# Moving the reciprocal-root refinement of the second layer norm from VectorE to GpSimd, with its new hand-offs

A Trainium2 kernel in raw Bass, reviewed for correctness before it was run.

## The reference

~~~python
import numpy as np
import jax
import jax.numpy as jnp
def _softmax(x, axis=-1):
    return jax.nn.softmax(x, axis=axis)
def _gelu(x):
    return jax.nn.gelu(x, approximate=True)
def _silu(x):
    return jax.nn.silu(x)
def _sigmoid(x):
    return jax.nn.sigmoid(x)
def _layernorm(x, axis=-1, eps=1e-05):
    m = jnp.mean(x, axis=axis, keepdims=True)
    v = jnp.var(x, axis=axis, keepdims=True)
    return (x - m) / jnp.sqrt(v + eps)
def _scatter_add(tgt, idx, src, axis=0):
    return tgt.at[idx].add(src)
def _segment_sum(src, seg, n):
    return jax.ops.segment_sum(src, seg, n)
kernel_name = 'mk_decoder_postln_d1_seqx_r2_44c2c3'
def setup_inputs(seed: int=0):
    np.random.seed(seed)
    _w = jnp.asarray
    def _rec_inputs():
        import jax
        import jax.numpy as jnp
        _rk = jax.random.key(seed)
        x = -0.0002928 + 1 * jax.random.normal(jax.random.fold_in(_rk, 1), (2, 1024, 512), jnp.float32)
        _lenS = 1024 - jax.random.randint(jax.random.fold_in(_rk, 7), (2,), 0, max(1, 1024 // 4) + 1, jnp.int32)
        _lenS2 = 2048 - jax.random.randint(jax.random.fold_in(_rk, 8), (2,), 0, max(1, 2048 // 4) + 1, jnp.int32)
        _ctx_1024P = jax.random.normal(jax.random.fold_in(_rk, 11), (2, 16, 512), jnp.float32)
        _ctx_1024c = jax.random.dirichlet(jax.random.fold_in(_rk, 511), 0.3 * jnp.ones((16,), jnp.float32), (2, 2048))
        _ctx_1024t = jnp.einsum('bsk,bkd->bsd', _ctx_1024c, _ctx_1024P)
        _ctx_1024t = _ctx_1024t * jax.lax.rsqrt(jnp.mean(jnp.square(_ctx_1024t)) + 1e-12) * 0.953939
        ctx_1024 = -1.39393e-06 + 0.999914 * (_ctx_1024t + 0.3 * jax.random.normal(jax.random.fold_in(_rk, 611), (2, 2048, 512), jnp.float32))
        return (x, ctx_1024)
    x, ctx_1024 = _rec_inputs()
    def _L0_attn_setup():
        import jax, jax.numpy as jnp
        import numpy as np
        B, T, C = (4, 2048, 512)
        H = 16
        D = C // H
        W_SCALE = 0.02
        key = jax.random.key(seed)
        ks = jax.random.split(key, 9)
        inp = {'x': jax.random.normal(ks[0], (B, T, C), dtype=jnp.float32)}
        for i, nm in enumerate(['q', 'k', 'v', 'o']):
            inp[f'W{nm}'] = jax.random.normal(ks[1 + i], (C, C), dtype=jnp.float32) * W_SCALE
            inp[f'b{nm}'] = jnp.zeros((C,), dtype=jnp.float32)
        return inp
    _L0_attn_all = _L0_attn_setup()
    _L0_attn_in = {k: v for k, v in _L0_attn_all.items() if k in ('Wq', 'bq', 'Wk', 'bk', 'Wv', 'bv', 'Wo', 'bo')}
    del _L0_attn_all
    def _L0_xattn_setup():
        import jax, jax.numpy as jnp
        import numpy as np
        DIM = 512
        HEADS = 16
        HEAD_DIM = DIM // HEADS
        SCALE = HEAD_DIM ** (-0.5)
        key = jax.random.key(seed)
        ks = jax.random.split(key, 7)
        b, n = (2, 1024)
        x1 = jax.random.normal(ks[0], (b, n, DIM), dtype=jnp.float32)
        x2 = jax.random.normal(ks[1], (b, n, DIM), dtype=jnp.float32)
        s = DIM ** (-0.5)
        wq = jax.random.normal(ks[2], (DIM, DIM), dtype=jnp.float32) * s
        wk = jax.random.normal(ks[3], (DIM, DIM), dtype=jnp.float32) * s
        wv = jax.random.normal(ks[4], (DIM, DIM), dtype=jnp.float32) * s
        wo = jax.random.normal(ks[5], (DIM, DIM), dtype=jnp.float32) * s
        bo = jax.random.normal(ks[6], (DIM,), dtype=jnp.float32) * 0.01
        return {'x1': x1, 'x2': x2, 'wq': wq, 'wk': wk, 'wv': wv, 'wo': wo, 'bo': bo}
    _L0_xattn_all = _L0_xattn_setup()
    _L0_xattn_in = {k: v for k, v in _L0_xattn_all.items() if k in ('wq', 'wk', 'wv', 'wo', 'bo')}
    del _L0_xattn_all
    def _L0_ffn_setup():
        import math
        import jax, jax.numpy as jnp
        import numpy as np
        E = 8
        K = 2
        CF = 1.25
        D = 512
        F = 1024
        B, S = (4, 1024)
        key = jax.random.key(seed)
        ks = jax.random.split(key, 8)
        sd = 1.0 / math.sqrt(D)
        sf = 1.0 / math.sqrt(F)
        return {'x': jax.random.normal(ks[0], (B, S, D), jnp.float32), 'router_w': jax.random.normal(ks[1], (D, E), jnp.float32) * sd, 'router_b': jnp.zeros((E,), jnp.float32), 'w1': jax.random.normal(ks[2], (E, D, F), jnp.float32) * sd, 'b1': jax.random.normal(ks[3], (E, F), jnp.float32) * 0.01, 'w2': jax.random.normal(ks[4], (E, F, D), jnp.float32) * sf, 'b2': jax.random.normal(ks[5], (E, D), jnp.float32) * 0.01}
    _L0_ffn_all = _L0_ffn_setup()
    _L0_ffn_in = {k: v for k, v in _L0_ffn_all.items() if k in ('router_w', 'router_b', 'w1', 'b1', 'w2', 'b2')}
    del _L0_ffn_all
    return {'x': x, 'ctx_1024': ctx_1024, 'L0_attn_Wq': _L0_attn_in['Wq'], 'L0_attn_bq': _L0_attn_in['bq'], 'L0_attn_Wk': _L0_attn_in['Wk'], 'L0_attn_bk': _L0_attn_in['bk'], 'L0_attn_Wv': _L0_attn_in['Wv'], 'L0_attn_bv': _L0_attn_in['bv'], 'L0_attn_Wo': _L0_attn_in['Wo'], 'L0_attn_bo': _L0_attn_in['bo'], 'L0_xattn_wq': _L0_xattn_in['wq'], 'L0_xattn_wk': _L0_xattn_in['wk'], 'L0_xattn_wv': _L0_xattn_in['wv'], 'L0_xattn_wo': _L0_xattn_in['wo'], 'L0_xattn_bo': _L0_xattn_in['bo'], 'L0_ffn_router_w': _L0_ffn_in['router_w'], 'L0_ffn_router_b': _L0_ffn_in['router_b'], 'L0_ffn_w1': _L0_ffn_in['w1'], 'L0_ffn_b1': _L0_ffn_in['b1'], 'L0_ffn_w2': _L0_ffn_in['w2'], 'L0_ffn_b2': _L0_ffn_in['b2']}
def reference(x, ctx_1024, L0_attn_Wq, L0_attn_bq, L0_attn_Wk, L0_attn_bk, L0_attn_Wv, L0_attn_bv, L0_attn_Wo, L0_attn_bo, L0_xattn_wq, L0_xattn_wk, L0_xattn_wv, L0_xattn_wo, L0_xattn_bo, L0_ffn_router_w, L0_ffn_router_b, L0_ffn_w1, L0_ffn_b1, L0_ffn_w2, L0_ffn_b2):
    import jax
    import jax.numpy as jnp
    def _L0_attn_ref(x, Wq, bq, Wk, bk, Wv, bv, Wo, bo):
        import jax, jax.numpy as jnp
        import numpy as np
        B, T, C = (4, 2048, 512)
        H = 16
        D = C // H
        W_SCALE = 0.02
        Bx, Tx, Cx = x.shape
        q = (x @ Wq.T + bq).reshape(Bx, Tx, H, D)
        k = (x @ Wk.T + bk).reshape(Bx, Tx, H, D)
        v = (x @ Wv.T + bv).reshape(Bx, Tx, H, D)
        q = jax.nn.elu(q) + 1.0
        k = jax.nn.elu(k) + 1.0
        kv = jnp.einsum('bthd,bthe->bhde', k, v)
        denom = jnp.einsum('bthd,bhd->bth', q, k.sum(axis=1))
        num = jnp.einsum('bthd,bhde->bthe', q, kv)
        out = num / jnp.clip(denom, 1e-06, None)[..., None]
        out = out.reshape(Bx, Tx, Cx)
        return out @ Wo.T + bo
    def _L0_xattn_ref(x1, x2, wq, wk, wv, wo, bo):
        import jax, jax.numpy as jnp
        import numpy as np
        DIM = 512
        HEADS = 16
        HEAD_DIM = DIM // HEADS
        SCALE = HEAD_DIM ** (-0.5)
        b, n, _ = x1.shape
        m = x2.shape[1]
        q = (x1 @ wq.T).reshape(b, n, HEADS, HEAD_DIM).transpose(0, 2, 1, 3)
        k = (x2 @ wk.T).reshape(b, m, HEADS, HEAD_DIM).transpose(0, 2, 1, 3)
        v = (x2 @ wv.T).reshape(b, m, HEADS, HEAD_DIM).transpose(0, 2, 1, 3)
        dots = jnp.einsum('bhnd,bhmd->bhnm', q, k) * SCALE
        attn = jax.nn.softmax(dots, axis=-1)
        out = jnp.einsum('bhnm,bhmd->bhnd', attn, v)
        out = out.transpose(0, 2, 1, 3).reshape(b, n, DIM)
        return out @ wo.T + bo
    def _L0_ffn_ref(x, router_w, router_b, w1, b1, w2, b2):
        import math
        import jax, jax.numpy as jnp
        import numpy as np
        E = 8
        K = 2
        CF = 1.25
        D = 512
        F = 1024
        B, S = (4, 1024)
        b, s, d = x.shape
        xf = x.reshape(-1, d)
        T = b * s
        A = T * K
        cap = max(1, int(math.ceil(CF * A / E)))
        logits = xf @ router_w + router_b
        probs = jax.nn.softmax(logits, axis=-1)
        topk_p, topk_i = jax.lax.top_k(probs, K)
        topk_p = topk_p / jnp.clip(topk_p.sum(-1, keepdims=True), 1e-09)
        a_tok = jnp.repeat(jnp.arange(T), K)
        a_exp = topk_i.reshape(-1)
        a_w = topk_p.reshape(-1)
        order = jnp.argsort(a_exp)
        se, st, sw = (a_exp[order], a_tok[order], a_w[order])
        counts = jnp.bincount(se, length=E)
        starts = jnp.cumsum(counts) - counts
        rank = jnp.arange(A) - starts[se]
        keep = rank < cap
        slot = jnp.where(keep, se * cap + rank, E * cap)
        buf = jnp.zeros((E * cap + 1, d), x.dtype).at[slot].set(xf[st])
        buf = buf[:-1].reshape(E, cap, d)
        h = jax.nn.gelu(jnp.einsum('ecd,edf->ecf', buf, w1) + b1[:, None, :], approximate=False)
        eo = jnp.einsum('ecf,efd->ecd', h, w2) + b2[:, None, :]
        eo_flat = jnp.concatenate([eo.reshape(E * cap, d), jnp.zeros((1, d), x.dtype)], axis=0)
        w = jnp.where(keep, sw, 0.0)[:, None]
        out = jnp.zeros_like(xf).at[st].add(eo_flat[slot] * w)
        return out.reshape(b, s, d)
    x = _layernorm(x + _L0_attn_ref(x, L0_attn_Wq, L0_attn_bq, L0_attn_Wk, L0_attn_bk, L0_attn_Wv, L0_attn_bv, L0_attn_Wo, L0_attn_bo), axis=-1)
    x = _layernorm(x + _L0_xattn_ref(x, ctx_1024, L0_xattn_wq, L0_xattn_wk, L0_xattn_wv, L0_xattn_wo, L0_xattn_bo), axis=-1)
    x = _layernorm(x + _L0_ffn_ref(x, L0_ffn_router_w, L0_ffn_router_b, L0_ffn_w1, L0_ffn_b1, L0_ffn_w2, L0_ffn_b2), axis=-1)
    return x
_drawn_inputs = setup_inputs
def setup_inputs(seed=0):
    import zlib
    import numpy as np
    out = dict(_drawn_inputs(seed))
    spreads = {'L0_attn_bq': (0.0, 0.8),
     'L0_attn_bk': (0.0, 0.8),
     'L0_attn_bv': (0.0, 0.1),
     'L0_attn_bo': (0.0, 0.1),
     'L0_ffn_router_b': (0.0, 0.1)}
    factors = {'L0_attn_Wq': 8.0, 'L0_attn_Wk': 5.138, 'L0_ffn_b1': 8.0, 'L0_ffn_b2': 8.0}
    for name, (base, spread) in spreads.items():
        noise = np.random.default_rng([zlib.crc32(name.encode()), seed]).standard_normal(out[name].shape)
        drawn = base * np.exp(spread * noise) if base else spread * noise
        out[name] = jnp.asarray(drawn.astype(out[name].dtype))
    for name, factor in factors.items():
        out[name] = (out[name] * factor).astype(out[name].dtype)
    return out
~~~

## The kernel before

This version passed the check below.

Parts that the change does not touch are left out, as marked.

~~~python
import itertools
import numpy as np
from contextlib import ExitStack
import concourse.bass as bass
from concourse import mybir
F32 = mybir.dt.float32
F32R = mybir.dt.float32r
I32 = mybir.dt.int32
U32 = mybir.dt.uint32
ALU = mybir.AluOpType
ACT = mybir.ActivationFunctionType
AX = mybir.AxisListType
P = 128
B, T, M, D = 2, 1024, 2048, 512
H, DH = 16, 32
HG = P // DH
NG = H // HG
NC = D // P
NT = T // P
NTOK = B * T
MT = M // P
HALF = 512
NH = T // HALF
HT = NT // NH
MCH = M // HALF
E, F, TOPK = 8, 1024, 2
NF = F // P
CAP = -(-5 * NTOK * TOPK // (4 * E))
NS = CAP // P
SLOTS = E * CAP
COLS = E * NS
FAR = 8192
SCALE = float(DH) ** -0.5
EPS = 1e-5
STK = 3 * DH
SHIFT = 2
RSQRT_MAGIC = 0x5F3759DF
HALF_MAGIC = RSQRT_MAGIC - 0x400000 - 2 ** 31
PASSES = 3
PIECE = HALF // 8
PIECES = HALF // PIECE
SHARE = P // PIECE
SHIFT_BLOCKS = 2
VQ = 4
PLACES = 3
MAXIMA_AHEAD = 32
BLOCK = 6 * ("max", "score") + ("score", "max", "score", "max")
WITH_PE, WITHOUT_PE, AT_END = "with TensorE", "without TensorE", "at the end of a block"
EARLY, LATE, WHOLE = "early", "late", "whole"
VT = MT // VQ
HC = CAP // 2
NUM, DEN = 6, 7
EO = 3
TILES_Y = 2
FOUR = 4
LAST_BEFORE_PLAIN = {(2 * NG - 1, 2)}
LATER_FOURS = {(8, 0), (8, 1), (10, 1), (13, 0), (13, 1)}
PARTS = 3
PIECES_Y = B * NT // TILES_Y
HALF_Y = B * NT // 2
IDLE = {"logits": 14, "ranks": 13, "table": 21, "turn_xe": 2}
WARM = 10
STATS_AT = {2: (0,), 3: (1,), 4: (2, 3), 5: (4, 5), 6: (6, 7)}
FINISH_BANKS = (6, 7, 4, 5, 0)
BY_VECTOR, BY_TENSOR = (2, 3), (0, 1)
# ... lines 66 to 101 left out
def program(nc, t):
    ctx = ExitStack()
    with ctx:
        def signal(name, by=1):
            return Signal(Semaphore(ctx.enter_context(nc.semaphore(name))), by)
        def signals(name, n, by=1):
            return [signal(f"{name}{i}", by) for i in range(n)]
        def signals_on(name, n):
            on = Semaphore(ctx.enter_context(nc.semaphore(name)))
            return [Signal(on) for _ in range(n)]
        def sb(name, shape, dt=F32):
            return ctx.enter_context(nc.sbuf_tensor(name, shape, dt))
        q_parts = nc.dram_tensor("q_parts", (B, NG, 2, P, T), F32).ap()
        k_parts = nc.dram_tensor("k_parts", (B, NG, 2, P, M), F32).ap()
        v_rows = nc.dram_tensor("v_rows", (B, NG, P, MT, P), F32).ap()
        zero_row_parts = nc.dram_tensor("zero_row_parts", (SHIFT, M), F32).ap()
        one_row_parts = nc.dram_tensor("one_row_parts", (SHIFT, M), F32).ap()
        x1_rows = nc.dram_tensor("x1_rows", (NTOK, D), F32).ap()
        x2_rows = nc.dram_tensor("x2_rows", (NTOK + P, D), F32).ap()
        y_rows = nc.dram_tensor("y_rows", (NTOK + P, D), F32).ap()
        x1_logit_parts = nc.dram_tensor("x1_logit_parts", (B, NH, P, HALF), F32).ap()
        pairs = [ctx.enter_context(nc.psum_tensor(f"banks{2 * i}", [P, 2, HALF], F32)) for i in range(4)]
# ... lines 124 to 136 left out
        stats = sb("stats", [P, 6])
        mean_var = sb("mean_var", [P, NT, 2])
        stats4 = sb("stats4", [P, B * NT // 4, 6])
        neg_shift = sb("neg_shift", [P, NT])
        rs_a, rs_b, rs_y = (sb(f"rsqrt_{n}", [P, NT]) for n in ("a", "b", "y"))
        max4 = sb("max4", [P, NT, HG, MCH])
        top = sb("top", [P, NT, HG])
        max_parts = sb("max_parts", [P, 2, SHIFT, HG, HT])
        TAIL_BYTES = 50624
# ... lines 146 to 169 left out
        slot, weight = put("slot", [P, TOPK, HT]), put("weight", [P, TOPK, HT])
        slot_i, slot_row, slot_col = (put(f"slot_{n}", [P, TOPK, HT], I32) for n in ("i", "row", "col"))
        top8 = put("top8", [P, HT, 8])
        idx8 = put("idx8", [P, HT, 8], U32)
# ... lines 174 to 177 left out
        earlier = put("earlier", [P, P])
        lane_no, col_no = put("lane_no", [P, P], I32), put("col_no", [P, COLS], I32)
        bxo_cols, router_scaled = put("bxo_cols", [P, NC]), put("router_scaled", [P, NC, E])
        table = put("table", [P, 2, COLS])
# ... lines 182 to 258 left out
        LAST = len(turns) - 1
        HALF_TURN = MT // 2
# ... lines 261 to 297 left out
        part_hi, part_lo = signal("part_hi"), signal("part_lo")
        ctx_v_summed, ctx_v_copied = signal("ctx_v_summed"), signal("ctx_v_copied")
        k_in = [signals(f"k_in{i}_", MCH, 16) for i in range(2)]
        q_in = signals("q_in", PLACES, 16)
        v_in = signals("v_in", VQ, 16)
        shift_in = signals("shift_in", PLACES, 32)
        ones_in, xwo_in, y_in = signals("ones_in", 2, 64), signal("xwo_in", 4 * 16), signals("y_in", NH, 16)
        parts_in = signal("parts_in", 16)
        max_scored, max_taken = signal("max_scored"), signal("max_taken")
        top_taken, inverted = signals_on("tops_inverses", 2)
        top_hi, shift_copied = signals_on("shift_parts", 2)
        shift_turned = signal("shift_turned")
        scored, exp_done = signal("scored"), signal("exp_done")
        num_summed, num_copied = signal("num_summed"), signal("num_copied")
        pair_added, divided, top_lo = signals_on("pool_done", 3)
        fours_added = signals("fours_added", FOUR, 16)
        last_pair_added = signal("last_pair_added")
        den_summed, den_copied = signal("den_summed"), signal("den_copied")
        counts_zero, router_ready, folded = signals_on("fold_done", 3)
        fold_in = signal("fold_in", 2 * 16)
        folds_summed, folds_turned = signals_on("folds_summed", 2)
        fold_copied, parts_copied = signal("fold_copied"), signal("parts_copied")
        xo_summed, xo_added = signal("xo_summed"), signal("xo_added")
        shift_ready, x2_done = signal("shift_ready"), signal("x2_done")
        router_exp = signal("router_exp")
        parts_summed, logits_summed, ranks_summed, table_summed = signals_on("router_summed", 4)
        logits_done, logits_shifted, chosen_ready, before_ready, ranks_taken, hot_ready, table_added = \
            signals_on("routing_done", 7)
        before_moved = signal("before_moved")
        x2_out = signals("x2_out", NH, 32)
        w1_in, w2_in, b2_in = signal("w1_in", 16), signal("w2_in", 16), signals("b2_in", 2, 16)
        b1_in = signal("b1_in", 16)
        tok_ready = signal("tok_ready")
        xg_in = signals("xg_in", NS, 16)
        xe_turned, xe_split_hi, xe_split = signal("xe_turned"), signal("xe_split_hi"), signal("xe_split")
        w1_split_hi, w2_split_hi = signals_on("experts_hi", 2)
        w1_split, w2_split = signals_on("experts_split", 2)
        up_summed, hid_done = signal("up_summed"), signal("hid_done")
        hid_split_hi, hid_split = signal("hid_split_hi"), signal("hid_split")
        down_summed, slot_out = signal("down_summed"), signal("slot_out", 16)
        eo_biased, eo_ready, slot_ready = signals_on("eo_done", 3)
        y_added = signal("y_added", 16)
        yf_in = signals("yf_in", PIECES_Y, 16)
        final_stats, final_root = signal("final_stats"), signal("final_root")
        final_act = signal("final_act")
        out_done = signal("out_done", 16)
        dve_step, pool_step = (ctx.enter_context(nc.semaphore(n)) for n in ("dve_step", "pool_step"))
        signals_of = {
# ... lines 346 to 377 left out
            "load_fold": lambda: (fold_in,),
            "load_xwo": lambda: (xwo_in,),
            "zero_counts": lambda: (counts_zero,),
            "fold": lambda: (folds_summed, fold_copied, router_ready),
            "fold_turn": lambda: (folds_turned, folded),
            "max": lambda t, mc, k, j: (max_scored, max_taken),
            "shift_high": lambda t: (top_taken, top_hi),
            "shift_low": lambda t: (top_lo,),
            "shift": lambda t: (shift_turned, shift_copied),
            "load_shift": lambda t: (shift_in[t % PLACES],),
            "score": lambda t, s, j: (scored, exp_done),
            "num": lambda t, s: (num_summed,),
            "copy_num": lambda t: (num_copied,),
            "add_pair": lambda t, s: (last_pair_added,),
            "add_head": lambda t, s, j: (pair_added,),
            "add_four": lambda t, s: (fours_added[four_of(t, s)],),
            "den": lambda t, s: (den_summed,),
            "copy_num_tile": lambda t, k: (num_copied,),
            "copy_den": lambda t: (den_copied,),
            "invert": lambda t, q: (inverted,),
            "divide": lambda t, k: (divided,),
            "fetch_rows": lambda b, h: (y_in[h],),
            "rows": lambda b, h, k, part: (xo_summed, xo_added),
            "row_shift": lambda b, h: (shift_ready,),
            "x2": lambda b, h, k: (x2_done,),
            "store_x2": lambda b, h: (x2_out[h],),
            "fetch_parts": lambda b, h: (parts_in,),
            "parts": lambda b, h: (parts_summed, parts_copied),
            "logits": lambda b, h: (logits_summed, logits_done),
            "route_top": lambda b, h: (logits_shifted,),
            "route_exp": lambda b, h: (router_exp,),
            "route_counts": lambda b, h: (chosen_ready,) if (b, h) == (B - 1, NH - 1) else (chosen_ready, before_ready),
            "route_slots": lambda b, h: () if (b, h) == (B - 1, NH - 1) else (before_moved,),
            "ranks": lambda b, h: (ranks_summed, ranks_taken),
            "hot": lambda b, h, k: (hot_ready,),
            "table": lambda b, h: (table_summed, table_added),
            "fetch_w1": lambda e: (w1_in,),
            "fetch_w2": lambda e: (w2_in,),
            "fetch_b1": lambda: (b1_in,),
            "fetch_b2": lambda e: (b2_in[e % 2],),
            "tokens": lambda: (tok_ready,),
            "gather": lambda e, i: (xg_in[i],),
            "turn_xe": lambda e, i: (xe_turned, xe_split_hi, xe_split),
            "split_w1": lambda e, c: (w1_split_hi, w1_split),
            "split_w2": lambda e, f: (w2_split_hi, w2_split),
            "up": lambda e, f: (up_summed, hid_done, hid_split_hi, hid_split),
            "down": lambda e, i: (down_summed, eo_biased, eo_ready, y_added),
# ... lines 425 to 428 left out
            "final_stats": lambda q: (final_stats,),
            "final_root": lambda half: (final_root,),
            "final_act": lambda q: (final_act, out_done),
        }
# ... lines 433 to 440 left out
        SHARED = ("xq", "x1_logits", "ctx_k")
# ... lines 442 to 466 left out
        def emptied(unit):
            if unit[0] == "rows" and unit[-1] == LATE and unit[3] in BY_TENSOR:
                return x2_done[unit[1:-1]]
            return emptied_by[unit[0]][unit if unit[0] in SHARED else unit[1:]]
        def together(main, beside, beside_units, first, last):
            done = 0
            for i, _ in enumerate(main):
                while done < min(beside_units, beside_units * (i + 1 - first) // (last - first)):
                    next(beside, None)
                    done += 1
# ... lines 477 to 526 left out
        SUM_UNITS = NH * (2 * HT + NG + 1)
        def attention_rows(b):
            def stage(n):
# ... lines 530 to 533 left out
                if n < NT:
                    for pair in range(NG // 2):
                        do("heads", b, n, pair, ring=side_bank)
            def turn_x1(h, first):
                for k in (first, first + 1):
                    do("turn_x1", b, h, k, ring=side_bank)
            for n in range(HT + 2):
# ... lines 541 to 572 left out
        ROW_UNITS = NT + 2 + NG - 1 + 2 + NG
# ... lines 574 to 592 left out
        CONTEXT_UNITS = MCH * 4 * NG
        next_score_bank, next_s_bank = Ring(0, 1, 2), Ring(3, 4, 5)
        MAX_UNITS = MCH * HT * HG
# ... lines 596 to 653 left out
        def rows_of(b, h):
# ... lines 655 to 659 left out
            yield WITHOUT_PE
            do("row_root", b, h)
            yield WITHOUT_PE
            do("row_shift", b, h)
# ... lines 664 to 915 left out
        do("parts", b, h)
        do("row_root", b, h)
        do("row_shift", b, h)
        for k in range(HT // 2):
# ... lines 920 to 933 left out
        do("table", b, h, ring=next_s_bank)
        gates["tail"] = [x.now() for x in (divided, xo_summed, xo_added, x2_done, parts_copied, logits_done, logits_summed,
                                           router_exp, ranks_taken, table_added, table_summed, *x2_out)]
        do("tokens")
# ... lines 938 to 962 left out
        for e in range(E):
# ... lines 964 to 977 left out
            if last:
                do("final_root", 0)
                do("final_root", 1)
                for q in range(PIECES_Y):
                    do("final_act", q)
# ... lines 983 to 1033 left out
        def piece_y(q):
            first = q * TILES_Y % HALF_Y
            return yf_halves[q * TILES_Y // HALF_Y][:, first:first + TILES_Y, :]
        all_out_rows = t["out"].rearrange("b s d -> (b s) d")
        def out_rows(q):
# ... lines 1039 to 1363 left out
        def _(_eng):
# ... lines 1365 to 1454 left out
            def tile_statistics(row, n):
                step.settle(V.bn_stats(stats[:, :], row))
                step.settle(V.bn_aggr(mean_var[:, n, :], stats[:, :]))
            def turn_heads(b, n):
                dve.wait_ge(*att_t_hi[b, n])
                V.tensor_tensor(att_t[1][:, :, :].rearrange("p g n -> p (g n)"), bank(bank_of["turn_heads", b, n]),
                                att_t[0][:, :, :].bitcast(F32).rearrange("p g n -> p (g n)"), ALU.subtract) \
                    .then_inc(att_t_done.sem, 1)
            def project(b, n):
                row = x_nat[n // HT][:, n % HT, :]
                dve.wait_ge(*projected[b, n])
                dve.wait_ge(*x_biased[b, n // HT])
                V.tensor_tensor(row, bank(bank_of["project", b, n]), row, ALU.add).then_inc(row_added.sem, 1)
                dve.wait_ge(*row_added[b, n])
                tile_statistics(row, n % HT)
            def root_step(a, b, y):
                step.settle(V.tensor_tensor(b, y, y, ALU.mult))
                step.settle(V.tensor_tensor(b, b, a, ALU.mult))
                step.settle(V.scalar_tensor_tensor(y, b, 1.5, y, ALU.subtract, ALU.mult))
            def root_begun(n, first=0):
                cols = slice(first, first + n)
                var, a, b, y = mean_var[:, cols, 1], rs_a[:, cols], rs_b[:, cols], rs_y[:, cols]
                step.settle(V.tensor_scalar(a, var, EPS, 0.5, ALU.add, ALU.mult))
                step.settle(V.tensor_scalar(y.bitcast(I32), a.bitcast(I32), 1, None, ALU.logical_shift_right))
                step.settle(V.tensor_scalar(y.bitcast(I32), y.bitcast(I32), -1.0, float(HALF_MAGIC),
                                            ALU.mult, ALU.add))
                root_step(a, b, y)
            def root_ended(n, first=0):
                cols = slice(first, first + n)
                for _ in range(2):
                    root_step(rs_a[:, cols], rs_b[:, cols], rs_y[:, cols])
            def rsqrt_of_variances(n, first=0):
                root_begun(n, first)
                root_ended(n, first)
            def norm1(b, h):
                rsqrt_of_variances(HT)
                for k in range(HT):
                    done = V.tensor_scalar(x_nat[h][:, k, :], x_nat[h][:, k, :], mean_var[:, k, 0:1], rs_y[:, k:k + 1],
                                           ALU.subtract, ALU.mult)
                done.then_inc(x1_done.sem, 1)
            def split_part(stage, *key):
                unit = (stage, *key)
                hi, lo = out_parts[part_slot[unit]]
                dve.wait_ge(*part_hi[unit])
                V.tensor_tensor(lo[:, :], bank(bank_of[unit]), hi[:, :].bitcast(F32), ALU.subtract) \
                    .then_inc(part_lo.sem, 1)
            def turn_x1(b, h, k):
                if b:
                    dve.wait_ge(*x1_t_hi[b, h, k])
                    V.tensor_tensor(x1_parts[1][:, :, tile_of(k)],
                                    bank(bank_of["turn_x1", b, h, k]).rearrange("p (c n) -> p c n", c=NC),
                                    x1_parts[0][:, :, tile_of(k)].bitcast(F32), ALU.subtract).then_inc(x1_t_done.sem, 1)
            def take_max(t, mc, k, j):
                dve.wait_ge(*max_scored[t, mc, k, j])
                V.reduce_max(max4[:, tiles_of(t), :, :][:, k, j, mc:mc + 1], bank(bank_of["max", t, mc, k, j]), AX.X) \
                    .then_inc(max_taken.sem, 1)
# ... lines 1511 to 1542 left out
            def rows(b, h, k, part):
                row = y_nat[:, k, :]
                dve.wait_ge(*xo_summed[b, h, k, part])
                if part == LATE:
                    got = bank(bank_of["rows", b, h, k, LATE])
                    if k == BY_VECTOR[0]:
                        dve.wait_ge(*x2_done[b, h - 1, HT - 1])
                    if k in BY_VECTOR:
                        step.settle(V.tensor_tensor(row, got, row, ALU.add))
                    done = V.bn_stats(stats4[:, k, :], row if k in BY_VECTOR else got)
                    done.then_inc(xo_added.sem, 1)
                    if k == BY_TENSOR[-1]:
                        dve.wait_ge(*xo_added[b, h, k, LATE])
                        for n in range(HT):
                            done = V.bn_aggr(mean_var[:, n, :], stats4[:, n, :])
                        step.settle(done)
                    return
                dve.wait_ge(*y_in[h][b, h])
                V.tensor_tensor(row, bank(bank_of["rows", b, h, k, part]), row, ALU.add).then_inc(xo_added.sem, 1)
                if part != EARLY:
                    if k == 0 and (b or h):
                        dve.wait_ge(*x2_done[b, h - 1, HT - 1] if h else x2_done[b - 1, NH - 1, HT - 1])
                    dve.wait_ge(*xo_added[b, h, k, part])
                    tile_statistics(row, k)
            def parts(b, h):
                if (b, h) != (B - 1, NH - 1):
                    dve.wait_ge(*parts_summed[b, h])
                    dve.wait_ge(*parts_in[b, h])
                    V.tensor_tensor(log_parts[:, :], bank(bank_of["parts", b, h]), log_parts[:, :], ALU.add) \
                        .then_inc(parts_copied.sem, 1)
            def row_root(b, h):
                root_begun(HT)
            def row_shift(b, h):
                root_ended(HT)
                V.scalar_tensor_tensor(neg_shift[:, 0:HT], mean_var[:, 0:HT, 0], -1.0, rs_y[:, 0:HT],
                                       ALU.mult, ALU.mult).then_inc(shift_ready.sem, 1)
            def per_tile(x):
                return x.unsqueeze(2).to_broadcast([P, HT, E])
            def logits(b, h):
                step.settle(V.tensor_tensor(sv[:, :, :], per_tile(mean_var[:, 0:HT, 0]),
                                            router_sums[:, :].unsqueeze(1).to_broadcast([P, HT, E]), ALU.mult))
                dve.wait_ge(*logits_summed[b, h])
                V.tensor_tensor(lg[:, :, :], bank(bank_of["logits", b, h])[:, 0:HT * E]
                                .rearrange("p (n e) -> p n e", n=HT), sv[:, :, :], ALU.subtract) \
                    .then_inc(logits_done.sem, 1)
                dve.wait_ge(*logits_done[b, h])
                step.settle(V.tensor_tensor(lg[:, :, :], lg[:, :, :], per_tile(rs_y[:, 0:HT]), ALU.mult))
                step.settle(V.tensor_tensor(lg[:, :, :], lg[:, :, :],
                                            router_bias[:, :].unsqueeze(1).to_broadcast([P, HT, E]), ALU.add))
                for k in range(HT):
                    done = V.max(top8[:, k, :], lg[:, k, :])
                step.settle(done)
            def route_top(b, h):
                V.tensor_tensor(sv[:, :, :], top8[:, :, :], per_tile(top8[:, :, 0]), ALU.subtract) \
                    .then_inc(logits_shifted.sem, 1)
                for k in range(HT):
                    done = V.max_index(idx8[:, k, :], top8[:, k, :], lg[:, k, :])
                step.settle(done)
                step.settle(V.tensor_copy(idxf[:, :, :], idx8[:, :, :]))
            def route_counts(b, h):
                step.settle(V.tensor_tensor(
                    chosen[:, :, :, :], expert_no[:, :].unsqueeze(1).unsqueeze(1).to_broadcast([P, TOPK, HT, E]),
                    idxf[:, :, 0:TOPK].rearrange("p n k -> p k n").unsqueeze(3).to_broadcast([P, TOPK, HT, E]),
# ... lines 1606 to 1629 left out
            def ranks(b, h):
                rank = bank(bank_of["ranks", b, h])[:, 0:HT * E].rearrange("p (n e) -> p n e", n=HT)
                dve.wait_ge(*ranks_summed[b, h])
                V.tensor_scalar(kp[:, :, :], rank, float(CAP), None, ALU.is_lt)
                V.tensor_tensor(sv[:, :, :], rank, expert_base[:, :].unsqueeze(1).to_broadcast([P, HT, E]), ALU.add) \
                    .then_inc(ranks_taken.sem, 1)
            def route_slots(b, h):
# ... lines 1637 to 1640 left out
                step.settle(V.reduce_sum(slot[:, :, :], picked[:, :, :, :], AX.X))
                step.settle(V.tensor_scalar(slot[:, :, :], slot[:, :, :], float(FAR), None, ALU.add))
                step.settle(V.tensor_copy(slot_i[:, :, :], slot[:, :, :]))
                V.tensor_scalar(slot_row[:, :, :], slot_i[:, :, :], P - 1, None, ALU.bitwise_and)
# ... lines 1645 to 1664 left out
            def tokens():
                dve.wait_ge(*table_added[B - 1, NH - 1])
                step.settle(V.tensor_scalar(tok_f[:, :], table[:, 0, :], 0.0, empty_row[:, :], ALU.is_equal, ALU.mult))
                V.scalar_tensor_tensor(tok[:, :], tok_f[:, :], float(NTOK), table[:, 0, :], ALU.add, ALU.add) \
                    .then_inc(tok_ready.sem, 1)
            def turn_xe(e, i):
# ... lines 1671 to 1700 left out
            def finish(e, i):
# ... lines 1702 to 1708 left out
                step.settle(V.tensor_scalar(a, mean_var_s[:, i, 1:2], EPS, 0.5, ALU.add, ALU.mult))
                step.settle(V.tensor_scalar(y.bitcast(I32), a.bitcast(I32), 1, None, ALU.logical_shift_right))
                step.settle(V.tensor_scalar(y.bitcast(I32), y.bitcast(I32), -1.0, float(HALF_MAGIC),
                                            ALU.mult, ALU.add))
                for _ in range(3):
# ... lines 1714 to 1723 left out
            def final_statistics(q):
# ... lines 1725 to 1731 left out
                if q % (PIECES_Y // 2) == PIECES_Y // 2 - 1:
                    step.settle(done)
                    cols = slice((q + 1) * TILES_Y - HALF_Y, (q + 1) * TILES_Y)
                    a, y = root_a[:, cols], root_y[:, cols].bitcast(I32)
                    step.settle(V.tensor_scalar(a, mean_var_y[:, cols, 1], EPS, None, ALU.add))
                    step.settle(V.tensor_scalar(y, a.bitcast(I32), 1, None, ALU.logical_shift_right))
                    done = V.tensor_scalar(y, y, -1.0, float(RSQRT_MAGIC), ALU.mult, ALU.add)
                done.then_inc(final_stats.sem, 1)
            here = {"gate_loop": pass_gate, "gate_second": pass_gate, "gate_experts": pass_gate, "gate_tail": pass_gate,
# ... lines 1741 to 1744 left out
                    "add_pair": add_pair, "invert": invert, "zero_counts": zero_counts, "rows": rows,
                    "parts": parts, "row_root": row_root, "row_shift": row_shift, "fold": fold, "fold_turn": fold_turn, "logits": logits,
                    "route_top": route_top, "route_counts": route_counts, "route_weights": route_weights,
                    "ranks": ranks, "route_slots": route_slots, "hot": hot, "table": table_sums, "tokens": tokens,
# ... lines 1749 to 1754 left out
        def _(_eng):
# ... lines 1756 to 1868 left out
            def x2(b, h, k):
                row = y_nat[:, k, :]
                act.wait_ge(*shift_ready[b, h])
                late = ("rows", b, h, k, LATE)
                S.activation(row, bank(bank_of[late]) if late in bank_of and k in BY_TENSOR else row, ACT.Identity, bias=neg_shift[:, k:k + 1], scale=rs_y[:, k:k + 1]) \
                    .then_inc(x2_done.sem, 1)
            def fold():
                act.wait_ge(*folds_summed[()])
# ... lines 1877 to 1904 left out
            def up(e, f):
                first = bank_of["up", e, f] // 2
                act.wait_ge(*up_summed[e, f])
                act.wait_ge(*b1_in[()])
                if e or f >= 2:
                    act.wait_ge(*hid_split[e, f - 2] if f >= 2 else hid_split[e - 1, NF - 2 + f])
                S.activation(hid[f % 2][:, :].rearrange("p (h n) -> p h n", h=2), pairs[first][:, :, 0:HC],
                             ACT.Gelu, bias=b1c[:, e, f:f + 1]).then_inc(hid_done.sem, 1)
                act.wait_ge(*hid_done[e, f])
# ... lines 1914 to 1916 left out
            def final_act_rows(q):
                act.wait_ge(*final_root[q // (PIECES_Y // 2)])
                for n in range(q * TILES_Y, (q + 1) * TILES_Y):
                    done = S.activation(tile_y(n), tile_y(n), ACT.Identity, bias=neg_shift_y[:, n:n + 1],
# ... lines 1921 to 1933 left out
        def _(_eng):
            pool, G = Waits(nc.gpsimd), nc.gpsimd
            def load_consts():
                pool.wait_ge(*wk_first[NC - 1][NC - 1])
                for tile, src in ((identity, t["identity"]), (same_head, t["same_head"]), (head_of, t["head_of"]),
                                  (ones, t["ones"]), (expert_no, t["expert_no"]),
# ... lines 1940 to 1948 left out
            def pass_gate(name):
                for at in gates[name]:
                    pool.wait_ge(*at)
            def fetch_x(b, h):
                pool.wait_ge(*x_in[h][b, h])
                pool.wait_ge(*bias_in["o"]["xo"])
                for k in range(HT):
                    G.tensor_tensor(x_nat[h][:, k, :], x_nat[h][:, k, :], bias_rows["o"][:, :], ALU.add) \
                        .then_inc(x_biased.sem, 1)
            def add_head(t, s, j):
                a, b = probs_of(t, s - 1), probs_of(t, s)
                pool.wait_ge(*exp_done[t, s, j])
                pool.wait_ge(*num_summed[t, s - 1])
                G.tensor_tensor(a[:, j, :], a[:, j, :], b[:, j, :], ALU.add).then_inc(pair_added.sem, 1)
            def add_four(t, s):
                pool.wait_ge(*pair_added[t, s, HG - 1])
                G.dma_start(probs_of(t, s - 1)[:, :, :], probs_of(t, s - 3)[:, :, :], accum_op=ALU.add) \
                    .then_inc(fours_added[four_of(t, s)].sem, 16)
            def store_x1(b, h):
                pool.wait_ge(*x1_turned[b, h, HT - 1])
                pool.wait_ge(*bias_in["xo"]["xo"])
                for k in range(HT):
                    G.tensor_tensor(x_nat[h][:, k, :], x_nat[h][:, k, :], bias_rows["xo"][:, :], ALU.add) \
                        .then_inc(x1_biased.sem, 1)
            def shift_low(t):
                pool.wait_ge(*top_hi[t])
                G.tensor_tensor(max_parts[:, t % 2, 1], top[:, tiles_of(t), :].rearrange("p q j -> p j q"),
                                max_parts[:, t % 2, 0], ALU.subtract) \
                    .then_inc(top_lo.sem, 1)
            def divide(t, k):
                n, h = turns[t]
                b, g = groups[n]
                pool.wait_ge(*(num_copied[t, k] if t == LAST and k in BY_VECTOR else num_copied[t]))
                pool.wait_ge(*inverted[t, (k + 1) * SHARE - 1])
                if k == 0 and b:
                    pool.wait_ge(*xo_summed[b - 1, h, HT - 1, WHOLE])
                G.tensor_tensor(heads_t[:, g, h * HALF + k * P:h * HALF + (k + 1) * P],
                                num_c[t % 2][:, tile_of(k)], den_c[:, tile_of(k)], ALU.mult).then_inc(divided.sem, 1)
            def gather(e, i):
                pool.wait_ge(*scratch_init[()])
                for x in x2_out:
                    pool.wait_ge(*x.now())
                pool.wait_ge(*tok_ready[()])
                if e:
                    pool.wait_ge(*xe_turned[e - 1, i])
                turn = e * NS + i
                G.indirect_dma_start(out=xg[i][:, :], out_offset=None, in_=x2_rows,
                                     in_offset=bass.IndirectOffsetOnAxis(ap=tok[:, turn:turn + 1], axis=0)) \
                    .then_inc(xg_in[i].sem, 16)
            def down(e, i):
                turn = e * NS + i
                pool.wait_ge(*eo_ready[e, i])
                if turn:
                    pool.wait_ge(*y_added[down_order[turn - 1]])
                G.indirect_dma_start(out=y_rows, in_=eo[turn % EO][:, :], in_offset=None, compute_op=ALU.add,
                                     out_offset=bass.IndirectOffsetOnAxis(ap=tok[:, turn:turn + 1], axis=0)) \
                    .then_inc(y_added.sem, 16)
            def gather_y(e, i):
                turn = (E - 1) * NS + i
                pool.wait_ge(*y_added[down_order[-1]])
                pool.wait_ge(*xe_turned[E - 1, i])
                G.indirect_dma_start(out=xg[i][:, :], out_offset=None, in_=y_rows,
                                     in_offset=bass.IndirectOffsetOnAxis(ap=tok[:, turn:turn + 1], axis=0)) \
                    .then_inc(xg_in[i].sem, 16)
            def scatter(e, i):
                turn = e * NS + i
                pool.wait_ge(*slot_ready[e, i])
                pool.wait_ge(*out_done.now())
                G.indirect_dma_start(out=all_out_rows, in_=xg[i][:, :], in_offset=None,
                                     out_offset=bass.IndirectOffsetOnAxis(ap=tok[:, turn:turn + 1], axis=0),
                                     bounds_check=NTOK - 1, oob_is_err=False).then_inc(slot_out.sem, 16)
            step = Steps(pool, pool_step)
            def root_step(a, b, y):
                step.settle(G.tensor_tensor(b, y, y, ALU.mult))
                step.settle(G.tensor_tensor(b, b, a, ALU.mult))
                step.settle(G.tensor_scalar(b, b, 1.5, None, ALU.add))
                step.settle(G.tensor_tensor(y, b, y, ALU.mult))
            def final_roots(half):
                cols = slice(half * HALF_Y, (half + 1) * HALF_Y)
                a, b, y = root_a[:, cols], root_b[:, cols], root_y[:, cols]
                pool.wait_ge(*final_stats[(half + 1) * PIECES_Y // 2 - 1])
                step.settle(G.tensor_scalar(a, a, -0.5, None, ALU.mult))
                for _ in range(3):
                    root_step(a, b, y)
                step.settle(G.tensor_tensor(b, mean_var_y[:, cols, 0], y, ALU.mult))
                G.tensor_scalar(neg_shift_y[:, cols], b, -1.0, None, ALU.mult).then_inc(final_root.sem, 1)
            here = {"gate_loop": pass_gate, "gate_second": pass_gate, "gate_experts": pass_gate, "gate_tail": pass_gate,
                    "final_root": final_roots,
                    "load_consts": load_consts, "fetch_x": fetch_x, "shift_low": shift_low, "add_head": add_head, "add_four": add_four,
                    "store_x1": store_x1, "divide": divide,
                    "gather": gather, "gather_y": gather_y, "down": down, "scatter": scatter}
            for stage, *key in plan:
                if stage in here:
                    here[stage](*key)
            pool.wait_ge(*slot_out.now())
        @block.sync
        def _(_eng):
            sp, Q = Waits(nc.sync), nc.sync
            def pass_gate(name):
                for at in gates[name]:
                    sp.wait_ge(*at)
            def load_first(c):
                rows_of_chunk = tile_of(c)
                Q.dma_start(raw[0][:, c, :], chunks[0][rows_of_chunk, :]).then_inc(x_first[c].sem, 16)
                Q.dma_start(w_raw["k"][:, c, :], t["wk_t"][rows_of_chunk, :]).then_inc(wk_first[c].sem, 16)
            def load_values(c):
                Q.dma_start(w_raw["v"][:, c, :], t["wv_t"][tile_of(c), :]).then_inc(wv_first[c].sem, 16)
            def load_bias(n):
                if n == "q":
                    Q.dma_start(bq_col[:, :], t["bq_cols"]).then_inc(bias_in[n].sem, 16)
                else:
# ... lines 2060 to 2087 left out
            def store_x1(b, h):
                first = b * T + h * HALF
                sp.wait_ge(*x1_biased[b, h])
                Q.dma_start(x1_rows[first:first + HALF, :].rearrange("(n p) d -> p n d", p=P), x_nat[h][:, :, :]) \
                    .then_inc(x1_out[h].sem, 16)
            def store_parts(unit, dest):
# ... lines 2094 to 2162 left out
            def fetch_rows(b, h):
# ... lines 2164 to 2167 left out
                else:
                    sp.wait_ge(*folds_summed[()])
                first = (b * NT + h * HT) * P
                Q.dma_start(y_nat[:, :, :], x1_rows[first:first + HT * P, :].rearrange("(n p) d -> p n d", p=P)) \
                    .then_inc(y_in[h].sem, 16)
            def store_x2(b, h):
                first = (b * NT + h * HT) * P
                sp.wait_ge(*x2_done[b, h, HT - 1])
                for rows_of_all in (x2_rows, y_rows):
                    Q.dma_start(rows_of_all[first:first + HT * P, :].rearrange("(n p) d -> p n d", p=P),
                                y_nat[:, :, :]).then_inc(x2_out[h].sem, 16)
            def fetch_w1(e):
# ... lines 2180 to 2196 left out
            def fetch_y(q):
                sp.wait_ge(*y_added[down_order[-1]])
                if q >= PIECES_Y // 2:
                    sp.wait_ge(*w1_split[E - 1, NC - 1])
                first = q * TILES_Y
                Q.dma_start(piece_y(q), y_rows[first * P:(first + TILES_Y) * P, :]
                            .rearrange("(n p) d -> p n d", p=P)).then_inc(yf_in[q].sem, 16)
            def final_act_rows(q):
# ... lines 2205 to 2218 left out
def kernel(**inputs):
# ... lines 2220 to 2239 left out
    arrays["expert_no"] = np.tile(np.arange(E, dtype=f32), (P, 1))
    arrays["expert_base"] = np.tile(np.arange(E, dtype=f32) * CAP - FAR, (P, 1))
    arrays["token_no"] = (np.arange(B * NT)[None, :] * P + lane[:, None] - NTOK).astype(f32)
    arrays["empty_row"] = lane[:, None].astype(f32)
    arrays["lane_no"] = np.tile(lane.astype(np.int32), (P, 1))
    arrays["col_no"] = np.tile(np.arange(COLS, dtype=np.int32), (P, 1))
# ... lines 2246 to 2252 left out
    for name, a in arrays.items():
        t[name] = nc.dram_tensor(f"in_{name}", a.shape, mybir.dt.from_np(a.dtype), kind="ExternalInput").ap()
        ins[f"in_{name}"] = a
    t["out"] = nc.dram_tensor("out_0", (B, T, D), F32, kind="ExternalOutput").ap()
# ... lines 2257 to 2260 left out
~~~

## The change

The second layer norm's reciprocal root is a bit-trick guess followed by three Newton passes on tiny [P, 4] operands, and each dependent VectorE step costs a settle in the busy attention loop. The change leaves only the guess on VectorE, announces it with `root_guessed`, and lets GpSimd run the three passes and build `neg_shift` before raising `shift_ready`. The last half of the last batch lies on the critical tail, so it keeps the whole root on VectorE. `logits` gains a wait on `shift_ready`, because `rs_y` may now come from another engine.

~~~diff
--- before.py
+++ after.py
@@ -317,9 +317,9 @@
         fold_in = signal("fold_in", 2 * 16)
         folds_summed, folds_turned = signals_on("folds_summed", 2)
         fold_copied, parts_copied = signal("fold_copied"), signal("parts_copied")
         xo_summed, xo_added = signal("xo_summed"), signal("xo_added")
-        shift_ready, x2_done = signal("shift_ready"), signal("x2_done")
+        root_guessed, shift_ready, x2_done = signal("root_guessed"), signal("shift_ready"), signal("x2_done")
         router_exp = signal("router_exp")
         parts_summed, logits_summed, ranks_summed, table_summed = signals_on("router_summed", 4)
         logits_done, logits_shifted, chosen_ready, before_ready, ranks_taken, hot_ready, table_added = \
             signals_on("routing_done", 7)
@@ -397,8 +397,9 @@
             "invert": lambda t, q: (inverted,),
             "divide": lambda t, k: (divided,),
             "fetch_rows": lambda b, h: (y_in[h],),
             "rows": lambda b, h, k, part: (xo_summed, xo_added),
+            "row_root": lambda b, h: (root_guessed,),
             "row_shift": lambda b, h: (shift_ready,),
             "x2": lambda b, h, k: (x2_done,),
             "store_x2": lambda b, h: (x2_out[h],),
             "fetch_parts": lambda b, h: (parts_in,),
@@ -1475,17 +1476,15 @@
                 cols = slice(first, first + n)
                 var, a, b, y = mean_var[:, cols, 1], rs_a[:, cols], rs_b[:, cols], rs_y[:, cols]
                 step.settle(V.tensor_scalar(a, var, EPS, 0.5, ALU.add, ALU.mult))
                 step.settle(V.tensor_scalar(y.bitcast(I32), a.bitcast(I32), 1, None, ALU.logical_shift_right))
-                step.settle(V.tensor_scalar(y.bitcast(I32), y.bitcast(I32), -1.0, float(HALF_MAGIC),
-                                            ALU.mult, ALU.add))
-                root_step(a, b, y)
+                return V.tensor_scalar(y.bitcast(I32), y.bitcast(I32), -1.0, float(HALF_MAGIC), ALU.mult, ALU.add)
             def root_ended(n, first=0):
                 cols = slice(first, first + n)
-                for _ in range(2):
+                for _ in range(3):
                     root_step(rs_a[:, cols], rs_b[:, cols], rs_y[:, cols])
             def rsqrt_of_variances(n, first=0):
-                root_begun(n, first)
+                step.settle(root_begun(n, first))
                 root_ended(n, first)
             def norm1(b, h):
                 rsqrt_of_variances(HT)
                 for k in range(HT):
@@ -1570,16 +1569,20 @@
                     dve.wait_ge(*parts_in[b, h])
                     V.tensor_tensor(log_parts[:, :], bank(bank_of["parts", b, h]), log_parts[:, :], ALU.add) \
                         .then_inc(parts_copied.sem, 1)
             def row_root(b, h):
-                root_begun(HT)
+                root_begun(HT).then_inc(root_guessed.sem, 1)
             def row_shift(b, h):
+                if (b, h) != (B - 1, NH - 1):
+                    return
+                dve.wait_ge(*root_guessed[b, h])
                 root_ended(HT)
                 V.scalar_tensor_tensor(neg_shift[:, 0:HT], mean_var[:, 0:HT, 0], -1.0, rs_y[:, 0:HT],
                                        ALU.mult, ALU.mult).then_inc(shift_ready.sem, 1)
             def per_tile(x):
                 return x.unsqueeze(2).to_broadcast([P, HT, E])
             def logits(b, h):
+                dve.wait_ge(*shift_ready[b, h])
                 step.settle(V.tensor_tensor(sv[:, :, :], per_tile(mean_var[:, 0:HT, 0]),
                                             router_sums[:, :].unsqueeze(1).to_broadcast([P, HT, E]), ALU.mult))
                 dve.wait_ge(*logits_summed[b, h])
                 V.tensor_tensor(lg[:, :, :], bank(bank_of["logits", b, h])[:, 0:HT * E]
@@ -2022,8 +2025,18 @@
                 step.settle(G.tensor_tensor(b, y, y, ALU.mult))
                 step.settle(G.tensor_tensor(b, b, a, ALU.mult))
                 step.settle(G.tensor_scalar(b, b, 1.5, None, ALU.add))
                 step.settle(G.tensor_tensor(y, b, y, ALU.mult))
+            def row_root(b, h):
+                if (b, h) == (B - 1, NH - 1):
+                    return
+                a, b_, y = rs_a[:, 0:HT], rs_b[:, 0:HT], rs_y[:, 0:HT]
+                pool.wait_ge(*root_guessed[b, h])
+                step.settle(G.tensor_scalar(a, a, -1.0, None, ALU.mult))
+                for _ in range(3):
+                    root_step(a, b_, y)
+                step.settle(G.tensor_tensor(b_, mean_var[:, 0:HT, 0], y, ALU.mult))
+                G.tensor_scalar(neg_shift[:, 0:HT], b_, -1.0, None, ALU.mult).then_inc(shift_ready.sem, 1)
             def final_roots(half):
                 cols = slice(half * HALF_Y, (half + 1) * HALF_Y)
                 a, b, y = root_a[:, cols], root_b[:, cols], root_y[:, cols]
                 pool.wait_ge(*final_stats[(half + 1) * PIECES_Y // 2 - 1])
@@ -2032,9 +2045,9 @@
                     root_step(a, b, y)
                 step.settle(G.tensor_tensor(b, mean_var_y[:, cols, 0], y, ALU.mult))
                 G.tensor_scalar(neg_shift_y[:, cols], b, -1.0, None, ALU.mult).then_inc(final_root.sem, 1)
             here = {"gate_loop": pass_gate, "gate_second": pass_gate, "gate_experts": pass_gate, "gate_tail": pass_gate,
-                    "final_root": final_roots,
+                    "row_root": row_root, "final_root": final_roots,
                     "load_consts": load_consts, "fetch_x": fetch_x, "shift_low": shift_low, "add_head": add_head, "add_four": add_four,
                     "store_x1": store_x1, "divide": divide,
                     "gather": gather, "gather_y": gather_y, "down": down, "scatter": scatter}
             for stage, *key in plan:
~~~

## The check

The check is the build for the chip, then a run in the instruction-level simulator with its race detector on. The run must end, and the outputs must be finite and agree with the reference within bounds. The ways it can end:

A. it passes
B. a data race: two accesses to the same memory (SBUF, PSUM or DRAM) that nothing orders, a PSUM bank conflict among them
C. a semaphore race: a wait that different increments can meet, or an increment or clear that is not ordered with a wait and can change what the wait sees
D. deadlock or hang: instructions wait on each other for ever, whether the build finds the cycle, the simulator stops, or the run times out
E. NaN or inf turns up in an output or on the way
F. wrong values: finite, but they differ from the reference by more than the check allows
G. a read of memory that was never written or still holds another tile's data, or an access out of bounds
H. the build refuses the kernel: no space, an operand or instruction that the hardware rules do not allow, or a check of the builder such as low-precision accumulation
I. the chip stops the program with an error

## The review, before the run

**Numerics of the moved passes (least trusted).** VectorE's pass ends in `V.scalar_tensor_tensor(y, b, 1.5, y, ALU.subtract, ALU.mult)`, that is y ← (a·y² − 1.5)·y with a = 0.5(var+eps). Each pass flips the sign of y. Three passes flip it an odd number of times, so the guess must start negative. The `- 2 ** 31` in `HALF_MAGIC` does that by setting the float's sign bit.

Take var+eps = 1, so a = 0.5 with bits 0x3F000000. Shifted right by one this is 0x1F800000. Negating it and adding `HALF_MAGIC` gives about 0xBF7759DF, or −0.966. VectorE's passes then give about +0.998, −1, +1.

GpSimd's `root_step` is different: b = y²·a, then b + 1.5, then y = b·y. The new `row_root` first makes a = −0.5 with `G.tensor_scalar(a, a, -1.0, None, ALU.mult)`. The factor is then 1.5 − 0.5·0.933 = 1.033, which is positive. So y goes −0.966 → −0.998 → −1 and never changes sign.

`final_roots` can use this helper because `final_statistics` starts from `RSQRT_MAGIC`, without the sign bit. `row_root` starts from `HALF_MAGIC`, and nothing in the new code negates y.

The result is `rs_y` = −1/σ and `neg_shift` = −mean·y = +mean/σ. `x2` computes row·`rs_y` + `neg_shift` = −(row − mean)/σ, a layer norm of the right size and the wrong sign.

`logits` also multiplies by `rs_y`, so the logits are negated before the bias and the top two experts are wrong. The negated rows go to both `x2_rows` and `y_rows`, which feed the experts and the residual. Three of the four halves, 1536 of 2048 tokens, are affected. The last half keeps VectorE's three flips. The parity argument does not depend on the constant: the earlier version passed with three flips, and none cannot give the same sign.

**Guess to GpSimd.** The earlier steps of `root_begun` settle and its last write raises `root_guessed`. GpSimd waits on it before touching `rs_a`, `rs_b`, `rs_y` or `mean_var`. Safe.

**Reuse of `mean_var` and `rs_*`.** The next unit's `rows` waits on the previous half's `x2_done[..., HT - 1]` before `tile_statistics`. The late path has the same wait at `BY_VECTOR[0]`. ACT's `x2` waits on `shift_ready`, raised by GpSimd's last instruction, so GpSimd is finished. Another user of these tiles, `norm1`, likely must precede the second batch's heads and so the first `rows`; it stays in VectorE order. Safe.

**VectorE reads in `logits`.** These are covered by the new `dve.wait_ge(*shift_ready[b, h])`. For the last half VectorE itself raises the signal in `row_shift`, earlier in the plan.

**Counts.** `root_guessed` rises once per (b, h), four in all. `shift_ready` rises three times from GpSimd and once from VectorE. VectorE's increment follows its wait on the third half's `x2_done`, so the two increments cannot swap.

**Deadlock.** Both engines walk the same plan. GpSimd's `row_root` needs VectorE's part of the same unit, which waits on nothing later. Raising `shift_ready` at `row_root` rather than `row_shift` only makes it earlier. Safe.

**`norm1`.** It now settles the guess and runs three VectorE passes: the same arithmetic as one plus two.

**GpSimd legality.** All operands are small fp32 SBUF views, with no PSUM. The instruction forms and the strided `mean_var` read match `final_roots`. Every dependent step settles, as the Trainium skill's page "GPSIMD Engine Reference" asks when another core's partitions are read; here each core reads only its own partitions anyway.

**Finiteness.** The negative root is a stable fixed point, so no NaN or inf arises. Changed routing still goes through the capacity test.

**Build.** One more semaphore is added; the visible ones total roughly a hundred.

Chances: A 3%, B 2%, C 1%, D 1%, E 1%, F 90%, G 0.5%, H 1%, I 0.5%.

Forecast: F

## The result

The version gave wrong values.

~~~text
output 0 (2, 1024, 512): relative error 1.652e+00 (under 2e-2 is asked for); farthest at (1, 360, 371): -4.0149359703063965 for 4.917327880859375
~~~

## The repair

A later version passed the same check. Against the failing version:

~~~diff
--- before.py
+++ after.py
@@ -2025,21 +2025,23 @@
                 step.settle(G.tensor_tensor(b, y, y, ALU.mult))
                 step.settle(G.tensor_tensor(b, b, a, ALU.mult))
                 step.settle(G.tensor_scalar(b, b, 1.5, None, ALU.add))
                 step.settle(G.tensor_tensor(y, b, y, ALU.mult))
             def row_root(b, h):
                 if (b, h) == (B - 1, NH - 1):
                     return
                 a, b_, y = rs_a[:, 0:HT], rs_b[:, 0:HT], rs_y[:, 0:HT]
                 pool.wait_ge(*root_guessed[b, h])
-                step.settle(G.tensor_scalar(a, a, -1.0, None, ALU.mult))
                 for _ in range(3):
-                    root_step(a, b_, y)
+                    step.settle(G.tensor_tensor(b_, y, y, ALU.mult))
+                    step.settle(G.tensor_tensor(b_, b_, a, ALU.mult))
+                    step.settle(G.tensor_scalar(b_, b_, -1.5, None, ALU.add))
+                    step.settle(G.tensor_tensor(y, b_, y, ALU.mult))
                 step.settle(G.tensor_tensor(b_, mean_var[:, 0:HT, 0], y, ALU.mult))
                 G.tensor_scalar(neg_shift[:, 0:HT], b_, -1.0, None, ALU.mult).then_inc(shift_ready.sem, 1)
             def final_roots(half):
                 cols = slice(half * HALF_Y, (half + 1) * HALF_Y)
                 a, b, y = root_a[:, cols], root_b[:, cols], root_y[:, cols]
                 pool.wait_ge(*final_stats[(half + 1) * PIECES_Y // 2 - 1])
                 step.settle(G.tensor_scalar(a, a, -0.5, None, ALU.mult))
                 for _ in range(3):
                     root_step(a, b, y)
~~~

## Why

**The fault.** The guess and the passes come from two sign conventions. `root_begun` ends by adding `HALF_MAGIC`, which contains `- 2 ** 31`, so the guess has its sign bit set. VectorE's `root_step` ends in `V.scalar_tensor_tensor(y, b, 1.5, y, ALU.subtract, ALU.mult)`, so it multiplies y by a·y² − 1.5. That factor is negative near the root and flips the sign each pass. Three flips turn the negative guess into a positive root.

The new GpSimd `row_root` takes the same guess but first runs `G.tensor_scalar(a, a, -1.0, None, ALU.mult)`. It then calls the `root_step` that ends in `G.tensor_scalar(b, b, 1.5, None, ALU.add)` and a multiply by y. Its factor is 1.5 − a·y², the exact negative of VectorE's, and it never flips the sign.

With var + eps = 1, a is 0.5 and the guess is about −0.966. VectorE's passes give about +0.998, −1, +1. The GpSimd passes give about −0.998, −1, −1. The magnitude is right and the sign is wrong.

That helper suits `final_roots`, whose guess uses `RSQRT_MAGIC` without the sign bit.

**How the message comes about.** `rs_y` is −1/σ, and `neg_shift`, which is −mean·`rs_y`, is +mean/σ. The activation in `x2` therefore writes the negated layer norm, and `store_x2` sends it to both `x2_rows` and `y_rows`. `logits` multiplies by the same `rs_y`, so routing is decided on negated logits before the bias.

Three of the four halves take this path; `(B - 1, NH - 1)` keeps VectorE's passes. The reported point (1, 360, 371) lies in rows 0 to 511 of batch 1, an affected half. Its value of −4.01 for 4.92 has the opposite sign. It need not be an exact negative, because the expert output for a negated token is a different function of it and a last layer norm follows.

If the relative error is a ratio of norms, negating three quarters of the rows alone would give about the square root of 3, or 1.73. The tool's 1.652 is near that, but the definition is not shown.

**The repair.** It deletes the negation of `a` and replaces the call to `root_step` with the pass written out, using `G.tensor_scalar(b_, b_, -1.5, None, ALU.add)`. The factor is again a·y² − 1.5, with three flips, and this matches VectorE's arithmetic. The two edits belong together: with `a` negated and −1.5 added, the factor would be −(|a|·y² + 1.5) and y would grow every pass.

This cures the fault; no bound or test was loosened. The shared `root_step` is untouched, so `final_roots` keeps its own convention.

**What has nothing to do with it.** `root_guessed`, the wait in `logits`, the early return in `row_shift`, the single `shift_ready` increment and the change from one plus two passes to three in `rsqrt_of_variances` all stay as they were. The repaired version passes with them, race detector included.

**What is not settled.** No run separates the damage from negated rows from the damage from wrong routing. Tokens of the last half could also change, if the other tokens' changed routing alters their ranks against `CAP`; this was not run on its own.

## On a chip

The fault would do the same harm on a chip: three of the four halves would get a negated layer norm and wrongly routed tokens, with finite numbers and nothing in this arithmetic to raise an error. This rests on the code's arithmetic; no chip run is shown.

## The review in hindsight

The review was right in both letter and cause. The deciding step was to follow the sign of y through both versions of the pass: the `- 2 ** 31` in `HALF_MAGIC`, one flip per VectorE pass, no flip in GpSimd's `root_step`. It then asked why `final_roots` may use that helper and found the other constant, `RSQRT_MAGIC`. One worked number, −0.966, settled it without the full routing.

Two places were looser than they read. The claim that `norm1` "must precede the second batch's heads and so the first `rows`" gives a wrong reason, since the second batch's `norm1` follows that batch's heads; that it precedes the first `rows` leans on a plan whose order is left out, although `norm1` shares `rs_a`, `rs_b` and `rs_y` with the new GpSimd work. The repaired version, with the same waits, passed the race detector, which supports the conclusion.

The count of "1536 of 2048 tokens" covers those negated directly. It does not mention that the remaining 512 may change through ranks and capacity.

## What to carry to other kernels

When an iteration moves to another engine and is rewritten with the operations at hand, carry the sign of the state through every pass, starting from the actual seed. A factor and its negative converge to the same magnitude, so an odd number of passes can end at the wrong sign with finite, plausible values. Before reusing a helper, compare what its existing caller feeds it: here one seed had the sign bit set and the other did not.
